# A change to a kernel

A Trainium2 kernel in raw Bass. Each change is traced through the code before it is run; then its result is given, and at the end why.

## The inputs

From the reference program:

~~~python
kernel_name = 'mk_seq_postln_d1_jaxref_r8_8f351b'
~~~

The reference program's inputs, by name, type and shape:

~~~text
L0_attn_x: float32 [8, 512, 128]
L0_attn_Wq: float32 [128, 1024]
L0_attn_Wk: float32 [128, 1024]
L0_attn_Wv: float32 [128, 1024]
L0_attn_Wo: float32 [1024, 128]
L0_attn_null_k: float32 [1, 16, 1, 64]
L0_attn_null_v: float32 [1, 16, 1, 64]
L0_attn_logit_scale: float32 [16]
L0_ffn_wg: float32 [32, 128]
L0_ffn_w1: float32 [32, 128, 128]
L0_ffn_w2: float32 [32, 128, 128]
L0_ffn_w3: float32 [32, 128, 128]
L0_ffn_sw1: float32 [128, 128]
L0_ffn_sw2: float32 [128, 128]
L0_ffn_sw3: float32 [128, 128]
~~~

## The kernel

This version passes the check below. Parts that the changes do not touch are left out, as marked.

~~~python
from contextlib import ExitStack
import concourse.bass as bass
from concourse import mybir
F32 = mybir.dt.float32
F16 = mybir.dt.float16
BF16 = mybir.dt.bfloat16
I32 = mybir.dt.int32
U32 = mybir.dt.uint32
ALU = mybir.AluOpType
ACT = mybir.ActivationFunctionType
AX = mybir.AxisListType.X
NB, T, C, H, D = 8, 512, 128, 16, 64
E, TOPK, NG = 32, 4, 8
N = NB * T
CAP = int(1.25 * N * TOPK / E)
NT = N // 128
ROW = 130
FAR = 1 << 20
EPS = 1e-5
NEG = -1e30
OFF = [0, 512, 1024, 896]
LEN = [512, 384, 256, 128]
SEGS = [(0, 512, [0]), (512, 512, [1, 3]), (1024, 256, [2])]
LM = 7
PBUF = 3
PSPLIT = 896
class Count:
    def __init__(self, sem):
        self.sem = sem
        self.n = 0
class Queue:
    def __init__(self):
        self.todo = []
        self.seen = {}
    def wait(self, *marks):
        for mark in marks:
            if mark is None:
                continue
            count, value = mark
            if self.seen.get(id(count), 0) < value:
                self.seen[id(count)] = value
                self.todo.append(lambda e, s=count.sem, v=value: e.wait_ge(s, v))
    def do(self, fn, count=None, by=1):
        if count is None:
            self.todo.append(fn)
            return None
        count.n += by
        self.todo.append(lambda e, s=count.sem: fn(e).then_inc(s, by))
        return (count, count.n)
    def dma(self, fn, count):
        return self.do(fn, count, 16)
    def emit(self, e):
        for fn in self.todo:
            fn(e)
def build(nc, x, Wq, Wk, Wv, Wo, null_k, null_v, logit_scale, wg, w1, w2, w3, sw1, sw2, sw3, out):
    ctx = ExitStack()
    with ctx:
        def sb(name, shape, dt):
            return ctx.enter_context(nc.sbuf_tensor(name, shape, dt))
        def count(name):
            return Count(ctx.enter_context(nc.semaphore(name)))
        xe = nc.dram_tensor("xe_rows", (E * CAP, ROW), F32, kind="Internal").ap()
        y4 = nc.dram_tensor("y_rows", (N * TOPK, C), F32, kind="Internal").ap()
        x1t_d = nc.dram_tensor("x1_t", (C, N), F32, kind="Internal").ap()
# ... lines 65 to 68 left out
        KH = sb("KH", [128, 2, 512], F16)
        KL = sb("KL", [128, 2, 512], F16)
        QH = sb("QH", [128, 2, 512], F16)
        QL = sb("QL", [128, 2, 512], F16)
        VH = sb("VH", [128, 2, 4, 4, 65], F16)
        VL = sb("VL", [128, 2, 4, 4, 64], F16)
        PF = sb("PF", [128, PBUF, 1280], F32)
        PH = sb("PH", [128, PBUF, 1280], F16)
        PL = sb("PL", [128, PBUF, 1280], F16)
        Y = sb("Y", [128, 2, 4, 256], F32)
        R = sb("R", [128, 2, 4, 16], F32)
        BIG = sb("BIG", [128, 2816], F32)
        YT = BIG[:, 0:1024].rearrange("p (a n) -> p a n", a=2)
        RT = sb("RT", [16, 512], F32)
        WQH = sb("WQH", [128, 1024], F16)
        WQL = sb("WQL", [128, 1024], F16)
        WKH = sb("WKH", [128, 1024], F16)
        WKL = sb("WKL", [128, 1024], F16)
        WVH = sb("WVH", [128, 1024], F16)
        WVL = sb("WVL", [128, 1024], F16)
        UH = sb("UH", [128, 16], F16)
        UL = sb("UL", [128, 16], F16)
        WO = sb("WO", [128, 8, 128], F32)
        NVO = sb("NVO", [16, 128], F32)
        WGT = sb("WGT", [128, 32], F32)
        SW = sb("SW", [128, 3, 128], F32)
        X = sb("X", [128, 4, 128], F32)
        XR = sb("XR", [128, 4, 128], F32)
        XH = sb("XH", [128, 2, 512], F16)
        XL = sb("XL", [128, 2, 512], F16)
        X1 = sb("X1", [128, NT, 128], F32)
        X1T = sb("X1T", [128, 512], F32)
        PAY = sb("PAY", [128, 4, 4, ROW], F32)
        M0 = sb("M0", [128, 512], F32)
        JUNK = sb("JUNK", [128, 2, 512], F16)
        IDF = sb("IDF", [128, 128], F32)
        ID16 = sb("ID16", [128, 128], F16)
        NID16 = sb("NID16", [128, 128], F16)
        LT = sb("LT", [128, 128], BF16)
        ONES = sb("ONES", [128, 128], BF16)
        NS = sb("NS", [128, 2, 4, 16], F32)
        MXV = sb("MXV", [128, 2, 4, 4], F32)
        MM = sb("MM", [128, 2, 4, 4], F32)
        NG16 = sb("NG16", [128, 2, 4, 4], F16)
        NMD = sb("NMD", [128, 2, 4, 4], F32)
        PN = sb("PN", [128, 3, 4, 4], F32)
        MROW = sb("MROW", [4, 512], F16)
        D4 = sb("D4", [128, 2, 4], F32)
        RD = sb("RD", [128, 2, 4], F32)
        XA = sb("XA", [128, 2, 4, 128], F32)
        ST6 = sb("ST6", [128, 4, 6], F32)
        MV = sb("MV", [128, 4, 2], F32)
        VE = sb("VE", [128, 4], F32)
        RS = sb("RS", [128, 4], F32)
        MHALF = sb("MHALF", [128, 4], F32)
        IO8 = sb("IO8", [128, 8, 4], F32)
        IO32 = sb("IO32", [128, 4, 32], F32)
        LG = sb("LG", [128, 4, 32], F32)
        LMX = sb("LMX", [128, 4], F32)
        EX = sb("EX", [128, 4, 32], F32)
        SM = sb("SM", [128, 4], F32)
        RSM = sb("RSM", [128, 4], F32)
        SC = sb("SC", [128, 4, 32], F32)
        GM = sb("GM", [128, 4, 8], F32)
        G8 = sb("G8", [128, 4, 8], F32)
        GI = sb("GI", [128, 4, 8], U32)
        GIF = sb("GIF", [128, 4, 4], F32)
        EQ = sb("EQ", [128, 4, 8, 4], F32)
        KEEP = sb("KEEP", [128, 4, 8], F32)
        KM1 = sb("KM1", [128, 4, 8], F32)
        MS1 = EX
        MS = sb("MS", [128, 4, 32], F32)
        V8 = sb("V8", [128, 4, 8], F32)
        I8 = sb("I8", [128, 4, 8], U32)
        IF = sb("IF", [128, 4, 4], F32)
        SW4 = sb("SW4", [128, 4], F32)
        SWE = sb("SWE", [128, 4], F32)
        RW = sb("RW", [128, 4], F32)
        OH = sb("OH", [128, 4, 4, 32], BF16)
        MASK = sb("MASK", [128, 4, 32], BF16)
        BASE = sb("BASE", [128, 2, 32], F32)
        POS = sb("POS", [128, 4, 32], F32)
        PO = sb("PO", [128, 4, 4, 32], F32)
        PK = sb("PK", [128, 4, 4], F32)
        OV = sb("OV", [128, 4, 4], F32)
        DF = sb("DF", [128, 4, 4], F32)
        DEST = sb("DEST", [128, 4, 4], I32)
        LS = sb("LS", [128, 3, 16], F32)
        SB2 = sb("SB2", [128, 2, 44], F32)
        PS = ctx.enter_context(nc.psum_tensor("PS", [128, 8, 512], F32))
        STG16 = BIG[0:16, 2560:2816]
        spare = BIG[:, 2048:2560]
        NKB, NVB = spare[:, 0:128], spare[:, 128:256]
        WGS = spare[0:32, 256:384]
        NKC = STG16[:, 0:256].rearrange("p (a b) -> p a b", a=2)
# ... lines 164 to 201 left out
        STG = X1[:, :, :].rearrange("p a b -> p (a b)")
# ... lines 203 to 224 left out
        def fill_rows(i):
            nonlocal filled
            sp.wait(fill)
            if i < E * CAP // 2048:
                filled = sp.dma(lambda e: e.dma_start(
                    xe[i * 2048:(i + 1) * 2048, :].rearrange("(p k) r -> p k r", p=128), pay_rows), c_fill)
            else:
                i -= E * CAP // 2048
                filled = sp.dma(lambda e: e.dma_start(
                    y4[i * 2048:(i + 1) * 2048, :].rearrange("(p k) r -> p k r", p=128), pay_rows[:, :, 0:128]), c_fill)
        MISC = PS[:, 7, :]
# ... lines 236 to 315 left out
        c_y = count("c_y")
# ... lines 317 to 323 left out
        mark = {}
        def get(key):
            return None if key[1] < 0 else mark[key]
        taken = False
        def pause(n):
            for _ in range(n):
                yield
        def take():
            nonlocal taken
            while taken:
                yield
            taken = True
        def release(*marks):
            nonlocal taken, misc_free
            taken = False
            misc_free = list(marks)
        def load_x(b):
            sp.wait(get(("xT_pe", b - 1)))
            x_ld[b] = sp.dma(lambda e: e.dma_start(X[:, :, :], x_b[b]), c_x)
# ... lines 343 to 374 left out
        def proj_qk(u, kind, pp):
            nonlocal pj_use
            b, g = divmod(u, 4)
            wh, wl, hi = (WKH, WKL, KH) if kind == "k" else (WQH, WQL, QH)
            cols = slice((2 * g + pp) * 128, (2 * g + pp + 1) * 128)
            k = pj_use % 2
            pj_use += 1
            pe.wait(*mark["xT", b], *weights[kind], *pj_free[k])
            for i, (ww, xx) in enumerate(((wh, XH), (wl, XH), (wh, XL))):
                a = pe.do(lambda e, ww=ww, xx=xx, i=i: e.matmul(PS[:, 5 + k, :], ww[:, cols], xx[:, b % 2, :],
                                                               start=(i == 0), stop=(i == 2)), c_pj)
            mark["pj"] = (k, a)
        def proj_qk_high(u, kind, pp):
            hi = KH if kind == "k" else QH
            k, a = mark["pj"]
            act.wait(a, get((kind + "dma", u - 1)))
            mark["hi"] = (k, act.do(lambda e: e.activation(hi[:, pp, :], PS[:, 5 + k, :], ACT.Copy), c_aj))
        def proj_qk_low(u, kind, pp):
            hi = KH if kind == "k" else QH
            k, h = mark["hi"]
            pe.wait(h)
            a = pe.do(lambda e: e.matmul(PS[:, 5 + k, :], NID16[:, :], hi[:, pp, :], start=False, stop=True,
                                         skip_group_check=True), c_pj)
            mark["lo"] = (k, h, a)
        def proj_qk_copy(u, kind, pp):
            hi, lo = (KH, KL) if kind == "k" else (QH, QL)
            k, h, a = mark["lo"]
            act.wait(a)
            l = act.do(lambda e: e.activation(lo[:, pp, :], PS[:, 5 + k, :], ACT.Copy), c_aj)
            pj_free[k] = (l,)
            if pp == 1:
                s = u % 4
                sp.wait(h, l, k2one, get(("st", 4 * (u - 4) + 3)))
                A, B = slice(0, 64), slice(64, 128)
                if kind == "k":
                    moves = ((K1, A, 0, KH, A), (K1, B, 0, KL, A), (K1, A, 1, KL, B), (K1, B, 1, KH, B),
                             (K2, A, 0, KH, A), (K2, B, 1, KH, B))
                    cc = c_k[s]
                else:
                    moves = ((Q1, A, 0, QH, A), (Q1, B, 0, QH, A), (Q1, A, 1, QH, B), (Q1, B, 1, QH, B),
                             (Q2, A, 0, QL, A), (Q2, B, 1, QL, B))
                    cc = c_q[s]
                for dst, dp, ab, src, sq in moves:
                    mark[kind + "dma", u] = sp.dma(lambda e, dst=dst, dp=dp, ab=ab, src=src, sq=sq: e.dma_start(
                        dst[dp, s, ab, :, :].rearrange("p a t -> p (a t)"),
                        src[sq, :, :].rearrange("p a t -> p (a t)")), cc)
        def proj_v(u, half):
# ... lines 422 to 427 left out
            for q in range(2):
                t = slice((2 * half + q) * 128, (2 * half + q + 1) * 128)
                for i, (xx, ww) in enumerate(((XH, WVH), (XH, WVL), (XL, WVH))):
                    a = pe.do(lambda e, q=q, t=t, xx=xx, ww=ww, i=i: e.matmul(
                        PS[:, 5 + k, q * 256:(q + 1) * 256], xx[:, b % 2, t], ww[:, cols],
                        start=(i == 0), stop=(i == 2)), c_pj)
            mark["vproj", u, half] = a
            vcopies.append((v_copy, (u, half, k, a)))
        def v_copy(u, half, k, a):
            src = PS[:, 5 + k, :].rearrange("p (q h d) -> p q h d", q=2, h=4)
            dst = VH[:, u % 2, 2 * half:2 * half + 2, :, 0:64]
            act.wait(a, get(("pv", 4 * (u - 2) + 3)))
            h = act.do(lambda e: e.activation(dst, src, ACT.Copy), c_aj)
            dve.wait(a, h)
            l = dve.do(lambda e: e.tensor_tensor(VL[:, u % 2, 2 * half:2 * half + 2, :, :], src, dst,
                                                 ALU.subtract), c_dj)
            mark["v", u, half] = (h, l)
            pj_free[k] = (h, l)
        mx_free = {0: None, 1: None}
        mx_use = 0
        ttrs = [None, None]
        def max_bank(n, part):
            nonlocal mx_use, ttrs
            u, j = divmod(n, 4)
            ab, pp = j % 2, j // 2
            s, bank = u % 4, 2 + mx_use % 2
            pe.wait(mx_free[mx_use % 2], mark["kdma", u], mark["qdma", u])
            tiles = ([(3, 0)], [(2, 0), (0, 384)], [(1, 0)])[part]
            for q, c0 in tiles:
                a = pe.do(lambda e, q=q, c0=c0: e.matmul(
                    PS[:, bank, c0:c0 + 128 * (q + 1)], Q1[:, s, ab, pp, q * 128:(q + 1) * 128],
                    K1[:, s, ab, pp, 0:128 * (q + 1)], start=True, stop=True), c_mx)
            dve.wait(a, consts, get(("mfin", u - 2)))
            for q, c0 in tiles:
                w = 128 * (q + 1)
                k = c_ttr.n % 2
                dve.wait(ttrs[0])
                t = dve.do(lambda e, q=q, c0=c0, w=w, k=k: e.tensor_tensor_reduce(
                    JUNK[:, k, 0:w], PS[:, bank, c0:c0 + w], M0[:, 512 - w:512], 1.0, -3e38,
                    ALU.add, ALU.max, MXV[:, u % 2, q, 2 * ab + pp:2 * ab + pp + 1]), c_ttr)
                ttrs = [ttrs[1], t]
            mx_free[mx_use % 2] = t
            mx_use += 1
            if part == 2:
                mark["max", n] = t
        def row_max(u):
            b, g = divmod(u, 4)
            s = u % 4
            ns = NS[:, b % 2, :, 4 * g:4 * g + 4].rearrange("p q (pp ab) -> p q ab pp", ab=2)
            four = lambda t: t[:, u % 2, :, :].rearrange("p q (ab pp) -> p q ab pp", ab=2)
            dve.wait(mark["max", 4 * u + 3], mark["ns", b])
            a = dve.do(lambda e: e.tensor_tensor(four(MM), four(MXV), ns, ALU.max), c_dr)
            mark["mfin", u] = a
            yield
            dve.wait(a, get(("mT", u - 2)))
            ng = dve.do(lambda e: e.tensor_scalar(NG16[:, u % 2, :, :], MM[:, u % 2, :, :], -1.0, None, ALU.mult), c_dr)
            yield
            dve.wait(ng, get(("pn", u - 2)))
            nm = dve.do(lambda e: e.tensor_tensor(four(NMD), four(NG16), ns, ALU.add), c_dr)
            yield
            yield from take()
            rows = MISC[0:4, 0:256].bitcast(F16)
            pe.wait(ng, *misc_free)
            for q in range(4):
                a = pe.do(lambda e, q=q: e.transpose(rows[:, q * 128:(q + 1) * 128], NG16[:, u % 2, q, :],
                                                     ID16[:, :]), c_pm)
            mark["mT", u] = a
            yield
            act.wait(a, get(("mdma", u - 1)))
            a = act.do(lambda e: e.activation(MROW[:, :], rows, ACT.Copy), c_am)
            release(a)
            sp.wait(a, k2one)
            for ab in range(2):
                for pp in range(2):
                    p = 64 * (1 - ab)
                    mark["mdma", u] = sp.dma(lambda e, ab=ab, pp=pp, p=p: e.dma_start(
                        Q2[p:p + 1, s, ab, pp, :], MROW[2 * ab + pp:2 * ab + pp + 1, :]), c_mrow)
            yield
            act.wait(nm, get(("y", 4 * (u - 3) + 3)))
            mark["pn", u] = act.do(lambda e: e.activation(PN[:, u % 3, :, :], NMD[:, u % 2, :, :], ACT.Exp), c_aj)
            yield
        st_free = {0: None, 1: None}
        st_use = 0
        def scores(n, seg):
            nonlocal st_use
            u, j = divmod(n, 4)
            ab, pp = j % 2, j // 2
            s, bank = u % 4, st_use % 2
            c0, w, keys = SEGS[seg]
            pe.wait(st_free[bank], mark["kdma", u], mark["qdma", u], mark["mdma", u])
            for i in keys:
                o = OFF[i] - c0
                for kk, qq, first in ((K1, Q1, True), (K2, Q2, False)):
                    a = pe.do(lambda e, i=i, o=o, kk=kk, qq=qq, first=first: e.matmul(
                        PS[:, bank, o:o + LEN[i]], kk[:, s, ab, pp, i * 128:(i + 1) * 128],
                        qq[:, s, ab, pp, i * 128:512], start=first, stop=not first), c_st)
            mark["st", n] = a
            act.wait(a, get(("hc", n - PBUF)), get(("lc", n - PBUF)), get(("lp", n - PBUF)))
            a = act.do(lambda e: e.activation(PF[:, n % PBUF, c0:c0 + w], PS[:, bank, 0:w], ACT.Exp), c_exp)
            st_free[bank] = a
            st_use += 1
            pool.wait(a)
            if seg == 1:
                d = PF[:, n % PBUF, 512:1280].rearrange("p (k c) -> p k c", k=2)[:, :, 0:128]
                mark["mask", n, 1] = pool.do(lambda e, d=d: e.affine_select(
                    out=d, in_=d, compare_op=ALU.is_ge, fill=0.0, base=0, pattern=[[0, 2], [1, 128]],
                    channel_multiplier=-1), c_mask)
            else:
                d = PF[:, n % PBUF, c0:c0 + 128]
                mark["mask", n, seg] = pool.do(lambda e, d=d: e.affine_select(
                    out=d, in_=d, compare_op=ALU.is_ge, fill=0.0, base=0, pattern=[[1, 128]],
                    channel_multiplier=-1), c_mask)
        def high_p(n):
            masks = [mark["mask", n, k] for k in range(3)]
            act.wait(*masks, get(("pv", n - PBUF)))
            mark["hc", n] = act.do(lambda e: e.activation(PH[:, n % PBUF, :], PF[:, n % PBUF, :], ACT.Copy), c_hc)
        def low_p(n):
            masks = [mark["mask", n, k] for k in range(3)]
            for eng, cc, c0, c1 in ((dve, c_lc, 0, PSPLIT), (pool, c_lp, PSPLIT, 1280)):
                eng.wait(*masks, mark["hc", n], get(("pv", n - PBUF)))
                a = eng.do(lambda e, c0=c0, c1=c1: e.tensor_tensor(
                    PL[:, n % PBUF, c0:c1], PF[:, n % PBUF, c0:c1], PH[:, n % PBUF, c0:c1], ALU.subtract), cc)
                mark["lc" if eng is dve else "lp", n] = a
        def values(n, qs):
            u, j = divmod(n, 4)
            ab, pp = j % 2, j // 2
            h = 2 * pp + ab
            bank = 4
            pe.wait(mark["hc", n], mark["lc", n], mark["lp", n], *mark["v", u, 0], *mark["v", u, 1], get(("y", n - 1)))
            for q in qs:
                for i in range(q + 1):
                    c0 = OFF[i] + 128 * (q - i)
                    p, vs = slice(c0, c0 + 128), u % 2
                    pe.do(lambda e, q=q, i=i, p=p, vs=vs: e.matmul(
                        PS[:, bank, q * 65:q * 65 + 65], PH[:, n % PBUF, p], VH[:, vs, i, h, :],
                        start=(i == 0), stop=False))
                    pe.do(lambda e, q=q, i=i, p=p, vs=vs: e.matmul(
                        PS[:, bank, q * 65:q * 65 + 64], PH[:, n % PBUF, p], VL[:, vs, i, h, :],
                        start=False, stop=False))
                    a = pe.do(lambda e, q=q, i=i, p=p, vs=vs: e.matmul(
                        PS[:, bank, q * 65:q * 65 + 65], PL[:, n % PBUF, p], VH[:, vs, i, h, :],
                        start=False, stop=(i == q)), c_pv)
            mark["pv", n] = a
        def take_y(n):
            u, j = divmod(n, 4)
            b, g = divmod(u, 4)
            ab, pp = j % 2, j // 2
            col, h = 2 * ab + pp, 2 * pp + ab
            acc = PS[:, 4, 0:260].rearrange("p (q d) -> p q d", q=4)
            pn = PN[:, u % 3, :, col]
            dve.wait(mark["pv", n], mark["pn", u], get(("rd", n - 2)))
            a = dve.do(lambda e: e.tensor_tensor(D4[:, n % 2, :], acc[:, :, 64], pn, ALU.add), c_y)
            yield
            dve.wait(a, get(("y", n - 2)))
            a = dve.do(lambda e: e.reciprocal(RD[:, n % 2, :], D4[:, n % 2, :]), c_y)
            mark["rd", n] = a
            yield
            dve.wait(a, get(("yT", u - 2)), get(("rT", b - 2)))
            mark["r", b] = dve.do(lambda e: e.tensor_tensor(R[:, b % 2, :, 4 * g + h], RD[:, n % 2, :], pn, ALU.mult), c_y)
            mark["y", n] = dve.do(lambda e: e.tensor_tensor(
                Y[:, u % 2, :, h * 64:(h + 1) * 64], acc[:, :, 0:64],
                RD[:, n % 2, :].unsqueeze(2).broadcast_to((128, 4, 64)), ALU.mult), c_y)
            yield
        def reload_x(b):
            sp.wait(get(("xa0", b - 1)))
            mark["xr", b] = sp.dma(lambda e: e.dma_start(XR[:, :, :], x_b[b]), c_xr)
        def unit_out(u):
            b, g = divmod(u, 4)
            s = b % 2
            for pp in range(2):
                yield from take()
                pe.wait(mark["y", 4 * u + 3], *misc_free)
                for q in range(4):
                    a = pe.do(lambda e, q=q, pp=pp: e.transpose(MISC[:, q * 128:(q + 1) * 128],
                                                         Y[:, u % 2, q, pp * 128:(pp + 1) * 128], IDF[:, :]), c_pm)
                mark["yT", u] = a
                yield
                act.wait(a, get(("wo", u - 1)))
                a = act.do(lambda e, pp=pp: e.activation(YT[:, pp, :], MISC, ACT.Copy), c_am)
                release(a)
                yield
            if g == 3:
                yield from take()
                pe.wait(mark["r", b], *misc_free)
                for q in range(4):
                    a = pe.do(lambda e, q=q: e.transpose(MISC[0:16, q * 128:(q + 1) * 128], R[:, s, q, :],
                                                         IDF[:, :]), c_pm)
                mark["rT", b] = a
                yield
                act.wait(a, get(("wo", u - 4)))
                a = act.do(lambda e: e.activation(RT[:, :], MISC[0:16, :], ACT.Copy), c_am)
                release(a)
                yield
            yield from take()
            pe.wait(nvo, l_wo, *misc_free)
            for q in range(4):
                o, t = MISC[:, q * 128:(q + 1) * 128], slice(q * 128, (q + 1) * 128)
                pe.do(lambda e, o=o, t=t: e.matmul(o, YT[:, 0, t], WO[:, 2 * g, :], start=True, stop=False))
                a = pe.do(lambda e, o=o, t=t: e.matmul(o, YT[:, 1, t], WO[:, 2 * g + 1, :],
                                                       start=False, stop=(g < 3)), c_pm)
                if g == 3:
                    a = pe.do(lambda e, o=o, t=t: e.matmul(o, RT[:, t], NVO[:, :], start=False, stop=True), c_pm)
                if q == 1:
                    yield
            mark["wo", u] = a
            yield
            dve.wait(a, mark["xr", b], get(("x1", b - 2)), get(("xa", u - 1)))
            a = dve.do(lambda e: e.tensor_tensor(
                XA[:, s, :, :].rearrange("p q c -> p (q c)"), MISC,
                (XR[:, :, :] if g == 0 else XA[:, s, :, :]).rearrange("p q c -> p (q c)"), ALU.add), c_dm)
            mark["xa", u] = a
            if g == 0:
                mark["xa0", b] = a
            release(a)
            yield
        def finish(b):
            s = b % 2
            def step(fn, *waits, cc=None):
                dve.wait(*waits)
                return dve.do(fn, cc or c_dv)
            while ("xa", 4 * b + 3) not in mark:
                yield
# ... lines 650 to 656 left out
            pool.wait(a, mark["xa", 4 * b + 3])
            a = pool.do(lambda e: e.tensor_scalar(VE[:, :], MV[:, :, 1], EPS, None, ALU.add), c_pg)
            pool.wait(a)
            rs = pool.do(lambda e: e.tensor_tensor(RS[:, :], VE[:, :], MHALF[:, :], ALU.pow), c_pg)
            yield from pause(6)
            for q in range(4):
                a = step(lambda e, q=q: e.tensor_scalar(
                    X1[:, 4 * b + q, :], XA[:, s, q, :], MV[:, q, 0:1], RS[:, q:q + 1], ALU.subtract, ALU.mult),
                    rs, *stage_free)
            mark["x1", b] = x1 = a
            yield from pause(3)
            yield from take()
            pe.wait(x1, *misc_free)
            for q in range(4):
                a = pe.do(lambda e, q=q: e.transpose(MISC[:, q * 128:(q + 1) * 128], X1[:, 4 * b + q, :],
                                                     IDF[:, :]), c_pm)
            mark["xT1", b] = a
            yield from pause(2)
            act.wait(a, get(("gate", b - 1)), get(("xts", b - 1)))
            a = act.do(lambda e: e.activation(X1T[:, :], MISC, ACT.Copy), c_am)
            release(a)
            sp.wait(a)
            mark["xts", b] = sp.dma(lambda e: e.dma_start(x1t_d[:, b * 512:(b + 1) * 512], X1T[:, :]), c_xts)
            yield from pause(2)
            yield from take()
            pe.wait(a, wgt, *misc_free)
            for q in range(4):
                g = pe.do(lambda e, q=q: e.matmul(MISC[:, q * 32:(q + 1) * 32], X1T[:, q * 128:(q + 1) * 128],
                                                  WGT[:, :], start=True, stop=True), c_pm)
            mark["gate", b] = g
            yield from pause(2)
            a = step(lambda e: e.tensor_copy(LG[:, :, :].rearrange("p q e -> p (q e)"), MISC[:, 0:128]),
                     g, get(("ex", b - 1)), cc=c_dm)
# ... lines 690 to 693 left out
            a = step(lambda e: e.tensor_tensor(LG[:, :, :], LG[:, :, :],
                                               LMX[:, :].unsqueeze(2).broadcast_to((128, 4, 32)), ALU.subtract), a)
            act.wait(a)
            ex = act.do(lambda e: e.activation(EX[:, :, :], LG[:, :, :], ACT.Exp), c_aj)
            mark["ex", b] = ex
            yield
            a = step(lambda e: e.tensor_reduce(SM[:, :], EX[:, :, :], AX, ALU.add), ex)
            yield
            a = step(lambda e: e.reciprocal(RSM[:, :], SM[:, :]), a)
            yield
            a = step(lambda e: e.tensor_tensor(SC[:, :, :], EX[:, :, :],
                                               RSM[:, :].unsqueeze(2).broadcast_to((128, 4, 32)), ALU.mult), a)
            yield
            a = step(lambda e: e.tensor_reduce(
# ... lines 708 to 710 left out
            for q in range(4):
                a = step(lambda e, q=q: e.max(G8[:, q, :], GM[:, q, :]), a if q == 0 else None)
            yield
            for q in range(4):
                a = step(lambda e, q=q: e.max_index(GI[:, q, :], G8[:, q, :], GM[:, q, :]), a if q == 0 else None)
            yield
            a = step(lambda e: e.tensor_copy(GIF[:, :, :], GI[:, :, 0:4]), a)
            yield
            for q in range(4):
                a = step(lambda e, q=q: e.tensor_tensor(
                    EQ[:, q, :, :], IO8[:, :, :], GIF[:, q, :].unsqueeze(1).broadcast_to((128, 8, 4)),
                    ALU.is_equal), a if q == 0 else None)
            yield
            a = step(lambda e: e.tensor_reduce(KEEP[:, :, :].rearrange("p q g -> p (q g)"),
                                               EQ[:, :, :, :].rearrange("p q g k -> p (q g) k"), AX, ALU.add), a)
            yield
            g4 = lambda t: t[:, :, :].rearrange("p q (g i) -> p (q g) i", i=4)
            b4 = lambda t: t[:, :, :].rearrange("p q g -> p (q g)").unsqueeze(2).broadcast_to((128, 32, 4))
            step(lambda e: e.tensor_scalar(KM1[:, :, :], KEEP[:, :, :], -1.0, None, ALU.add), a)
            a = step(lambda e: e.tensor_tensor(g4(MS1), g4(SC), b4(KEEP), ALU.mult))
            yield
            a = step(lambda e: e.tensor_tensor(g4(MS), g4(MS1), b4(KM1), ALU.add), a)
            yield
            for q in range(4):
                a = step(lambda e, q=q: e.max(V8[:, q, :], MS[:, q, :]), a if q == 0 else None)
            yield
            v8 = a
# ... lines 738 to 755 left out
            def mask_of(e, q):
                with nc.allow_low_precision(reason="sums of four zeros and ones, at most 1"):
                    return e.tensor_reduce(MASK[:, q, :], OH[:, q, :, :].rearrange("p k e -> p e k"), AX, ALU.add)
# ... lines 759 to 765 left out
            for q in range(4):
                for r in range(q + 1):
                    a = pe.do(lambda e, q=q, r=r: e.matmul(
                        MISC[:, q * 32:(q + 1) * 32], LT[:, :] if r == q else ONES[:, :], MASK[:, r, :],
                        start=(r == 0), stop=(r == q)), c_pm)
            for r in range(4):
                a = pe.do(lambda e, r=r: e.matmul(MISC[:, 128:160], ONES[:, :], MASK[:, r, :],
                                                  start=(r == 0), stop=(r == 3)), c_pm)
            mark["pos", b] = a
            yield from pause(2)
            base = BASE[:, b % 2, :]
            p = step(lambda e: e.tensor_tensor(
                POS[:, :, :], MISC[:, 0:128].rearrange("p (q e) -> p q e", q=4),
                base.unsqueeze(1).broadcast_to((128, 4, 32)), ALU.add), a, mark.get("base"), cc=c_dm)
            a = step(lambda e: e.tensor_tensor(BASE[:, (b + 1) % 2, :], MISC[:, 128:160], base, ALU.add), cc=c_dm)
            mark["base"] = a
            release(a)
            yield
            for q in range(4):
                a = step(lambda e, q=q: e.tensor_tensor(
                    PO[:, q, :, :], OH[:, q, :, :], POS[:, q, :].unsqueeze(1).broadcast_to((128, 4, 32)),
                    ALU.mult), p if q == 0 else None)
                if q % 2:
                    yield
            a = step(lambda e: e.tensor_reduce(PK[:, :, :].rearrange("p q k -> p (q k)"),
                                               PO[:, :, :, :].rearrange("p q k e -> p (q k) e"), AX, ALU.add), a)
            yield
            step(lambda e: e.tensor_scalar(DF[:, :, :], IF[:, :, :], float(CAP), None, ALU.mult), a)
            a = step(lambda e: e.tensor_scalar(OV[:, :, :], PK[:, :, :], float(CAP), float(FAR), ALU.is_ge, ALU.mult))
            yield
            a = step(lambda e: e.tensor_tensor(DF[:, :, :], DF[:, :, :], PK[:, :, :], ALU.add), a)
            yield
            a = step(lambda e: e.tensor_tensor(DF[:, :, :], DF[:, :, :], OV[:, :, :], ALU.add), a)
            yield
            while left or ready:
                scatter()
            mark["dest", b] = step(lambda e: e.tensor_copy(DEST[:, :, :], DF[:, :, :]), a, get(("scat", b - 1)), filled)
            mark["payw", b] = step(lambda e: e.tensor_tensor(
                PAY[:, :, :, 129], V8[:, :, 0:4], RW[:, :].unsqueeze(2).broadcast_to((128, 4, 4)), ALU.mult), w)
            yield
            act.wait(get(("scat", b - 1)), filled, x1)
            pool.wait(get(("scat", b - 1)), filled)
            for q in range(4):
                t = 4 * b + q
                mark["payx", b, q] = act.do(lambda e, q=q, t=t: e.activation(
                    PAY[:, q, :, 0:128], X1[:, t, :].unsqueeze(1).broadcast_to((128, 4, 128)), ACT.Copy), c_aj)
                mark["payi", b, q] = pool.do(lambda e, q=q, t=t: e.iota(
                    PAY[:, q, :, 128:129].bitcast(I32), pattern=[[1, 4], [0, 1]], base=t * 512,
# ... lines 814 to 819 left out
        def scatter():
            if not left and ready:
                b = ready.pop(0)
                left.extend((b, q, k) for q in range(4) for k in range(4))
            if not left:
                return
            b, q, k = left.pop(0)
            pool.wait(mark["dest", b], mark["payw", b], mark["payx", b, q], mark["payi", b, q], filled)
            mark["scat", b] = pool.dma(lambda e: e.indirect_dma_start(
                out=xe[:, :], out_offset=bass.IndirectOffsetOnAxis(ap=DEST[:, q, k:k + 1], axis=0),
                in_=PAY[:, q, k, :], in_offset=None, bounds_check=E * CAP - 1, oob_is_err=False), c_sc)
            mark["scats", b] = mark.get(("scats", b), 0) + 1
        c_xts = count("c_xts")
        todo = {}
        def at(ms, fn, *args):
            todo.setdefault(ms, []).append((fn, args))
        for b in range(NB):
            o = 16 * b
# ... lines 838 to 852 left out
        NH = 16 * NB
        slow, quick, ys, outq = [], [], [], []
        def tick(gens):
            while gens:
                try:
                    next(gens[0])
                    return True
                except StopIteration:
                    gens.pop(0)
            return False
        def drain(gens):
            while gens:
                for g in (quick, outq, slow):
                    tick(g)
        for ms in range(-17, NH + 3):
            mine = todo.pop(ms, [])
            live, mlive = 0 <= ms < NH, 0 <= ms + LM < NH
            vlive, plive = 0 <= ms - 2 < NH, 0 <= ms - 1 < NH
            pick = lambda *fns: [t for t in mine if t[0] in fns]
            def run(jobs):
                for fn, args in jobs:
                    fn(*args)
            qk, vv = pick(proj_qk), pick(proj_v)
            vc, vcopies = vcopies, []
            run(pick(load_x, reload_x, fill_rows))
            if (ms + LM - 4) % 4 == 0 and 0 <= (ms + LM - 4) // 4 < 4 * NB:
                drain(quick)
                quick.append(row_max((ms + LM - 4) // 4))
            for fn, args in pick(x_transpose, null_scores):
                quick.append(fn(*args))
            if 0 <= ms - 3 < NH:
                ys.append(take_y(ms - 3))
            if live:
                scores(ms, 0)
            tick(ys)
            if mlive:
                max_bank(ms + LM, 0)
            run(vc)
            if plive:
                high_p(ms - 1)
            run(qk)
            tick(ys)
            tick(quick)
            if live:
                scores(ms, 1)
            for fn, args in qk:
                proj_qk_high(*args)
            while tick(ys):
                pass
            if mlive:
                max_bank(ms + LM, 1)
            tick(outq)
            if plive:
                low_p(ms - 1)
            tick(quick)
            tick(slow)
            if live:
                scores(ms, 2)
            tick(slow)
            if vlive:
                values(ms - 2, (0, 1))
            tick(outq)
            tick(quick)
            for fn, args in qk:
                proj_qk_low(*args)
            if mlive:
                max_bank(ms + LM, 2)
            tick(slow)
            if vlive:
                values(ms - 2, (2,))
            tick(outq)
            tick(quick)
            run(vv)
            for fn, args in qk:
                proj_qk_copy(*args)
            if vlive:
                values(ms - 2, (3,))
            tick(slow)
            if ms - 3 >= 0 and (ms - 3) % 4 == 3:
                u = (ms - 3) // 4
                outq.append(unit_out(u))
                if u % 4 == 3:
                    slow.append(finish(u // 4))
            scatter()
            if ms % 2:
                scatter()
        drain(outq)
        drain(slow)
        while left or ready:
            scatter()
        assert not todo
        ph1 = K1[:, :, :, :, :].rearrange("p a b c d -> p (a b c d)").bitcast(F32)
        X1TA = K2[:, :, :, :, :].rearrange("p a b c d -> p (a b c d)").bitcast(F32)
        HZ = Q1[:, :, :, :, :].rearrange("p a b c d -> p (a b c d)").bitcast(F32)
        ph2 = Q2[:, :, :, :, :].rearrange("p a b c d -> p (a b c d)").bitcast(F32)
        EW = ph1[:, 0:1536].rearrange("p (s w n) -> p s w n", s=4, w=3)
        HS = ph1[:, 1536:2816].rearrange("p (s n) -> p s n", s=2)
        OUT = BIG[:, 0:2560].rearrange("p (s k n) -> p s k n", s=4, k=5)
        XE = ph2[:, 0:3900].rearrange("p (s k r) -> p s k r", s=6, k=5)
        XET = PF[:, 0:2, 0:640]
        SIL = Y[:, :, :, :].rearrange("p s a b -> p s (a b)")
# ... lines 954 to 958 left out
        def load_w(e_):
            s = e_ % 4
            sp.wait(get(("o_pe", e_ - 4)), *att_done)
            for i, w in enumerate((w1, w3, w2)):
                ew_ld[e_] = sp.dma(lambda e, i=i, w=w: e.dma_start(EW[:, s, i, :], w[e_]), c_w[s])
# ... lines 964 to 976 left out
        for ch in range(8):
            t = slice(ch * 512, (ch + 1) * 512)
            b1, b3 = ch % 2, 2 + ch % 2
            pe.wait(l_xa, l_sw, *att_done, st_free[0], st_free[1], mx_free[0], mx_free[1], *pj_free[0],
                    *pj_free[1], zt.get(ch - 2))
            pe.do(lambda e, t=t, b1=b1: e.matmul(PS[:, b1, :], SW[:, 0, :], X1TA[:, t], start=True, stop=True), c_ph)
            a = pe.do(lambda e, t=t, b3=b3: e.matmul(PS[:, b3, :], SW[:, 1, :], X1TA[:, t], start=True, stop=True), c_ph)
            act.wait(a, zt.get(ch - 2))
            s = act.do(lambda e, ch=ch, b1=b1: e.activation(SIL[:, ch % 2, 0:512], PS[:, b1, :], ACT.Silu), c_as)
            dve.wait(a, s)
            zt[ch] = dve.do(lambda e, ch=ch, t=t, b3=b3: e.tensor_tensor(HZ[:, t], PS[:, b3, :], SIL[:, ch % 2, 0:512],
                                                                         ALU.mult), c_dh)
        c_pz = count("c_pz")
        c_dz = count("c_dz")
        z = {}
        for b in range(NB):
            bank = 4 + b % 2
            pe.wait(zt[7], z.get(b - 2))
            for q in range(4):
                t = 4 * b + q
                a = pe.do(lambda e, q=q, t=t, bank=bank: e.matmul(
                    PS[:, bank, q * 128:(q + 1) * 128], HZ[:, t * 128:(t + 1) * 128], SW[:, 2, :],
                    start=True, stop=True), c_pz)
            dve.wait(a, *(mark["payx", b, q] for q in range(4)), mark["xT1", b])
            x1b = X1[:, 4 * b:4 * b + 4, :].rearrange("p q c -> p (q c)")
            z[b] = dve.do(lambda e, bank=bank, x1b=x1b: e.tensor_tensor(x1b, PS[:, bank, :], x1b, ALU.add), c_dz)
        xe_e = xe.rearrange("(e p k) r -> e p k r", e=E, k=5)
        m2 = {}
        g2 = m2.get
        def load_rows(e_):
            s = e_ % 6
            sp.wait(mark["scat", NB - 1], g2(("scat", e_ - 6)), g2(("tr", e_ - 6)), g2(("out", e_ - 6)))
            m2["xe", e_] = sp.dma(lambda e: e.dma_start(XE[:, s, :, :], xe_e[e_]), c_xe[s])
        def turn(e_):
            s = e_ % 6
            pe.wait(m2["xe", e_], g2(("xet", e_ - 1)), zt[7], z[6], z[7], *misc_free)
            for k in range(5):
                o = PS[:, 0, k * 128:(k + 1) * 128] if k < 3 else PS[:, 1, (k - 3) * 128:(k - 2) * 128]
                a = pe.do(lambda e, k=k, o=o: e.transpose(o, XE[:, s, k, 0:128], IDF[:, :]), c_pt)
            m2["tr", e_] = a
            dve.wait(a, g2(("h", e_ - 2)))
            dve.do(lambda e: e.tensor_copy(XET[:, e_ % 2, 0:384], PS[:, 0, 0:384]), c_dt)
            m2["xet", e_] = dve.do(lambda e: e.tensor_copy(XET[:, e_ % 2, 384:640], PS[:, 1, 0:256]), c_dt)
        def hidden(e_):
            s = e_ % 4
            pe.wait(ew_ld[e_], m2["xet", e_], g2(("sil", e_ - 1)), g2(("hs", e_ - 1)))
            for w, bank in ((0, 2), (1, 4)):
                for hf in range(2):
                    a = pe.do(lambda e, w=w, bank=bank, hf=hf: e.matmul(
                        PS[:, bank + hf, 0:320], EW[:, s, w, :], XET[:, e_ % 2, hf * 320:(hf + 1) * 320],
                        start=True, stop=True), c_ph)
            m2["h", e_] = a
            sil = SIL[:, e_ % 2, 0:640].rearrange("p (a n) -> p a n", a=2)
            act.wait(a, g2(("hs", e_ - 2)))
            m2["sil", e_] = act.do(lambda e: e.activation(sil, PS[:, 2:4, 0:320], ACT.Silu), c_as)
            dve.wait(a, m2["sil", e_], g2(("o_pe", e_ - 2)))
            m2["hs", e_] = dve.do(lambda e: e.tensor_tensor(
                HS[:, e_ % 2, :].rearrange("p (a n) -> p a n", a=2), PS[:, 4:6, 0:320], sil, ALU.mult), c_dh)
        def outs(e_):
            s = e_ % 4
            pe.wait(m2["hs", e_], g2(("out", e_ - 1)))
            for k in range(5):
                o = PS[:, 6, k * 128:(k + 1) * 128] if k < 3 else PS[:, 7, (k - 3) * 128:(k - 2) * 128]
                a = pe.do(lambda e, k=k, o=o: e.matmul(o, HS[:, e_ % 2, k * 128:(k + 1) * 128], EW[:, s, 2, :],
                                                       start=True, stop=True), c_po)
# ... lines 1042 to 1076 left out
        BUF = [X1TA[:, 0:2048], X1TA[:, 2048:4096], ph2[:, 0:2048], ph2[:, 2048:4096]]
        ACC = PF[:, :, 0:1024].rearrange("p s (a n) -> p s a n", a=2)
# ... lines 1079 to 1082 left out
        def load_y(b):
            sp.wait(*(m2["scat", E - 1 - i] for i in range(4)), m2["out", E - 1], zt[7], g3(("add", b - 4)))
            m3["ld", b] = sp.dma(lambda e: e.dma_start(
                BUF[b % 4].rearrange("p (q f) -> p q f", q=4), y4_b[b]), c_y4[b % 4])
# ... lines 1087 to 1089 left out
        OT = flat32(PH, 1024).rearrange("p (s q c) -> p s q c", s=2, q=4)
        PR = flat32(PL, 1024).rearrange("p (s q c) -> p s q c", s=2, q=4)
        def stats(k2):
            sbx = SB2[:, k2, :]
            return (sbx[:, 0:24].rearrange("p (q s) -> p q s", q=4), sbx[:, 24:32].rearrange("p (q s) -> p q s", q=4),
                    sbx[:, 32:36], sbx[:, 36:40], sbx[:, 40:44])
        def add_up(b):
# ... lines 1097 to 1100 left out
            st, mv, ve, rs, nb_ = stats(k2)
            pool.wait(m3["ld", b], g3(("add", b - 2)), m2["hs", E - 1])
            pair = pool.do(lambda e: e.tensor_tensor(PR[:, k2, :, :], yk[:, :, 2, :], yk[:, :, 3, :], ALU.add), c_pf)
            dve.wait(m3["ld", b], g3(("x2", b - 2)), m2["h", E - 1])
# ... lines 1105 to 1144 left out
        def _(e):
            pe.emit(e)
        @block.scalar
        def _(e):
            act.emit(e)
        @block.vector
        def _(e):
            dve.emit(e)
        @block.gpsimd
        def _(e):
            pool.emit(e)
        @block.sync
        def _(e):
            sp.emit(e)
_INS = ['L0_attn_x', 'L0_attn_Wq', 'L0_attn_Wk', 'L0_attn_Wv', 'L0_attn_Wo', 'L0_attn_null_k', 'L0_attn_null_v',
        'L0_attn_logit_scale', 'L0_ffn_wg', 'L0_ffn_w1', 'L0_ffn_w2', 'L0_ffn_w3', 'L0_ffn_sw1', 'L0_ffn_sw2',
        'L0_ffn_sw3']
def kernel(**inputs):
# ... lines 1163 to 1168 left out
    for name in _INS:
        a = _np.ascontiguousarray(inputs[name])
        arrays[f"in_{name}_dram"] = a
        args.append(nc.dram_tensor(f"in_{name}_dram", a.shape, _mybir.dt.from_np(a.dtype), kind="ExternalInput").ap())
    args.append(nc.dram_tensor("out_0_dram", (8, 512, 128), _mybir.dt.float32, kind="ExternalOutput").ap())
# ... lines 1174 to 1177 left out
~~~

## The check

Each version is built for the chip and then run in the instruction-level simulator with its race detector on. The run must end, and the outputs must be finite and agree with the reference within bounds. A version can fail by a data race, a semaphore race, a deadlock, NaN or inf, wrong values, a read of memory that it has not written, or a refusal by the build. The simulator fills memory that was never written with NaN and refuses most reads of bytes that still belong to an earlier tile.

## Change 1, to the kernel above

~~~diff
--- before.py
+++ after.py
@@ -484,7 +484,7 @@
             yield
             dve.wait(ng, get(("pn", u - 2)))
             nm = dve.do(lambda e: e.tensor_tensor(four(NMD), four(NG16), ns, ALU.add), c_dr)
-            yield
+            yield from pause(2)
             yield from take()
             rows = MISC[0:4, 0:256].bitcast(F16)
             pe.wait(ng, *misc_free)
@@ -548,24 +548,27 @@
                 a = eng.do(lambda e, c0=c0, c1=c1: e.tensor_tensor(
                     PL[:, n % PBUF, c0:c1], PF[:, n % PBUF, c0:c1], PH[:, n % PBUF, c0:c1], ALU.subtract), cc)
                 mark["lc" if eng is dve else "lp", n] = a
+        def pv_place(n, q):
+            return q if n % 2 == 0 or q == 3 else 4 + q
         def values(n, qs):
             u, j = divmod(n, 4)
             ab, pp = j % 2, j // 2
             h = 2 * pp + ab
-            bank = 4
-            pe.wait(mark["hc", n], mark["lc", n], mark["lp", n], *mark["v", u, 0], *mark["v", u, 1], get(("y", n - 1)))
+            pe.wait(mark["hc", n], mark["lc", n], mark["lp", n], *mark["v", u, 0], *mark["v", u, 1],
+                    get(("y", n - 1 if 3 in qs else n - 2)))
             for q in qs:
+                o = pv_place(n, q) * 65
                 for i in range(q + 1):
                     c0 = OFF[i] + 128 * (q - i)
                     p, vs = slice(c0, c0 + 128), u % 2
-                    pe.do(lambda e, q=q, i=i, p=p, vs=vs: e.matmul(
-                        PS[:, bank, q * 65:q * 65 + 65], PH[:, n % PBUF, p], VH[:, vs, i, h, :],
+                    pe.do(lambda e, o=o, i=i, p=p, vs=vs: e.matmul(
+                        PS[:, 4, o:o + 65], PH[:, n % PBUF, p], VH[:, vs, i, h, :],
                         start=(i == 0), stop=False))
-                    pe.do(lambda e, q=q, i=i, p=p, vs=vs: e.matmul(
-                        PS[:, bank, q * 65:q * 65 + 64], PH[:, n % PBUF, p], VL[:, vs, i, h, :],
+                    pe.do(lambda e, o=o, i=i, p=p, vs=vs: e.matmul(
+                        PS[:, 4, o:o + 64], PH[:, n % PBUF, p], VL[:, vs, i, h, :],
                         start=False, stop=False))
-                    a = pe.do(lambda e, q=q, i=i, p=p, vs=vs: e.matmul(
-                        PS[:, bank, q * 65:q * 65 + 65], PL[:, n % PBUF, p], VH[:, vs, i, h, :],
+                    a = pe.do(lambda e, q=q, o=o, i=i, p=p, vs=vs: e.matmul(
+                        PS[:, 4, o:o + 65], PL[:, n % PBUF, p], VH[:, vs, i, h, :],
                         start=False, stop=(i == q)), c_pv)
             mark["pv", n] = a
         def take_y(n):
@@ -573,20 +576,24 @@
             b, g = divmod(u, 4)
             ab, pp = j % 2, j // 2
             col, h = 2 * ab + pp, 2 * pp + ab
-            acc = PS[:, 4, 0:260].rearrange("p (q d) -> p q d", q=4)
+            places = PS[:, 4, 0:455].rearrange("p (q d) -> p q d", q=7)
+            parts = ((0, 4, 0),) if n % 2 == 0 else ((3, 4, 0), (0, 3, 4))
             pn = PN[:, u % 3, :, col]
             dve.wait(mark["pv", n], mark["pn", u], get(("rd", n - 2)))
-            a = dve.do(lambda e: e.tensor_tensor(D4[:, n % 2, :], acc[:, :, 64], pn, ALU.add), c_y)
+            for q0, q1, o in parts:
+                a = dve.do(lambda e, q0=q0, q1=q1, o=o: e.tensor_tensor(
+                    D4[:, n % 2, q0:q1], places[:, o + q0:o + q1, 64], pn[:, q0:q1], ALU.add), c_y)
             yield
             dve.wait(a, get(("y", n - 2)))
             a = dve.do(lambda e: e.reciprocal(RD[:, n % 2, :], D4[:, n % 2, :]), c_y)
             mark["rd", n] = a
             yield
             dve.wait(a, get(("yT", u - 2)), get(("rT", b - 2)))
+            for q0, q1, o in parts:
+                mark["y", n] = dve.do(lambda e, q0=q0, q1=q1, o=o: e.tensor_tensor(
+                    Y[:, u % 2, q0:q1, h * 64:(h + 1) * 64], places[:, o + q0:o + q1, 0:64],
+                    RD[:, n % 2, q0:q1].unsqueeze(2).broadcast_to((128, q1 - q0, 64)), ALU.mult), c_y)
             mark["r", b] = dve.do(lambda e: e.tensor_tensor(R[:, b % 2, :, 4 * g + h], RD[:, n % 2, :], pn, ALU.mult), c_y)
-            mark["y", n] = dve.do(lambda e: e.tensor_tensor(
-                Y[:, u % 2, :, h * 64:(h + 1) * 64], acc[:, :, 0:64],
-                RD[:, n % 2, :].unsqueeze(2).broadcast_to((128, 4, 64)), ALU.mult), c_y)
             yield
         def reload_x(b):
             sp.wait(get(("xa0", b - 1)))
@@ -605,7 +612,7 @@
                 act.wait(a, get(("wo", u - 1)))
                 a = act.do(lambda e, pp=pp: e.activation(YT[:, pp, :], MISC, ACT.Copy), c_am)
                 release(a)
-                yield
+                yield from pause(2)
             if g == 3:
                 yield from take()
                 pe.wait(mark["r", b], *misc_free)
@@ -617,7 +624,7 @@
                 act.wait(a, get(("wo", u - 4)))
                 a = act.do(lambda e: e.activation(RT[:, :], MISC[0:16, :], ACT.Copy), c_am)
                 release(a)
-                yield
+                yield from pause(2)
             yield from take()
             pe.wait(nvo, l_wo, *misc_free)
             for q in range(4):
@@ -884,23 +891,23 @@
                 ys.append(take_y(ms - 3))
             if live:
                 scores(ms, 0)
-            tick(ys)
             if mlive:
                 max_bank(ms + LM, 0)
+            tick(ys)
             run(vc)
             if plive:
                 high_p(ms - 1)
             run(qk)
-            tick(ys)
             tick(quick)
             if live:
                 scores(ms, 1)
             for fn, args in qk:
                 proj_qk_high(*args)
+            tick(ys)
+            if mlive:
+                max_bank(ms + LM, 1)
             while tick(ys):
                 pass
-            if mlive:
-                max_bank(ms + LM, 1)
             tick(outq)
             if plive:
                 low_p(ms - 1)
@@ -913,10 +920,10 @@
                 values(ms - 2, (0, 1))
             tick(outq)
             tick(quick)
+            if mlive:
+                max_bank(ms + LM, 2)
             for fn, args in qk:
                 proj_qk_low(*args)
-            if mlive:
-                max_bank(ms + LM, 2)
             tick(slow)
             if vlive:
                 values(ms - 2, (2,))
~~~

### Trace

1. The hunks, in order.
   - `row_max`: one `yield` after `nm` becomes `pause(2)`.
   - `values`: `pv_place` maps (n, q) to one of seven 65-column places in PSUM bank 4. The wait is on y(n-1) only when 3 is in `qs`, otherwise on y(n-2).
   - `take_y`: reads through `places`, in one part for even n and two for odd n. The Y multiplies now precede the R multiply. Touches D4, RD, R, Y, `c_y`.
   - `unit_out`: two `yield`s become `pause(2)`.
   - Main loop: the take_y ticks move after `max_bank(...,0)` and around `max_bank(...,1)`. `max_bank(...,2)` moves before `proj_qk_low`.

2. Pause in `row_max`. Could scores(4u) look up `mark["mdma", u]` before it exists? `row_max(u)` is appended at ms = 4u-3, and `quick` is ticked four times per ms, so twelve ticks come before ms = 4u. The generator needs about six: mfin, ng, nm, a pause, the transposes, then the copy and DMAs. Short holds of MISC by other generators leave room. Closed for the printed part; the length of x_transpose is left out.

3. Column arithmetic.
   - Even n: q = 0..3 at 0, 65, 130, 195.
   - Odd n: q = 0, 1, 2 at 260, 325, 390, and q = 3 at 195.
   - The last column used is 454, so the 0:455 view with seven places is exact, and 455 fp32 fit the 512-column bank.
   - Readers: even reads `places[:, 0:4]`; odd reads `places[:, 3:4]` and `places[:, 4:7]`.
   - D4, pn and RD use q0:q1 consistently, and `broadcast_to((128, q1 - q0, 64))` matches shapes (128,1,64) and (128,3,64).
   
   Values land where they are read.

4. Accumulation bits. Does `start=(i == 0)` of n = 5 in bank 4 damage n = 4's sums? The Trainium skill's PSUM page says the first matmul of a group clears has_written over the whole bank but leaves the data. Each q group runs to `stop=(i == q)` before another starts, and n = 4's groups are all complete when n = 5 begins. No later matmul adds to those places. Closed.

5. Byte overlap between n and n-1. The only shared place is 3, and `get(("y", n - 1 if 3 in qs else n - 2))` makes the q = 3 call wait for y(n-1). Places 0..2 or 4..6 were last read by take_y(n-2), which the earlier calls wait for. `mark["y", n]` is the last Y part. `c_y` rises in order on one strict-FIFO engine, so its value covers both parts and the D4 reads. No bytes overlap unordered.

6. Bank overlap between n and n-1. Bytes are disjoint, but is the bank? All seven places are in `PS[:, 4, ...]` on all 128 partitions. The PSUM page says a TensorE write and a VectorE read in the same bank and quadrant collide even at disjoint columns, with no arbitration in hardware. So something must order take_y(n-1)'s reads against PE's values(n, (0,1)). Take n = 5, ms = 7.
   - DVE at ms 7: ttr of max_bank(14, 0), D4 sum of n = 4 (reads bank 4), reciprocal, ttr of max_bank(14, 1), then the Y multiply reading bank 4, then R.
   - PE at ms 7: scores(7,0), max_bank(14,0), scores(7,1), max_bank(14,1), scores(7,2), then values(5,(0,1)) writing columns 260..389.

7. Which PE waits before that write reach the DVE reads?
   - `mark["lc", 5]` comes from low_p(5) at ms 6, ahead of take_y(4) on DVE.
   - y(3) is earlier still.
   - max_bank part 1 waits for the bank's previous user, part 2 of ms 6. Part 0 waits for part 1 of ms 6. Both precede take_y(4).
   - scores waits `st_free`, an ACT exp. That ACT op waits for hc, lc and lp of n-3 (low_p(4) among them), all ahead of take_y(4).
   - The v marks of this u are earlier copies.
   
   None reaches the D4 sum or the Y multiply of n = 4. The old code closed it with `get(("y", n - 1))` on every call.

8. Can a DVE-side wait order it the other way? take_y(4) waits pv(4), pn(1), rd(2), y(2), and yT/rT where present. ttr of max_bank(14,1) waits a PE matmul issued before values(5,(0,1)). None waits for values(5,...). So neither order holds: the bank 4 write of n = 5 and the bank 4 reads of n = 4 are unordered.

9. Other trips. At n = 0, `get` returns None for negative keys and no reader exists. At n = 1 (ms 3), take_y(0) reads places 0..3 while values(1,(0,1)) writes 260..389 with no y wait (y(-1) is None). Here the v marks and lc(1) are again older than take_y(0), so the exposure starts at n = 1. It recurs to n = 127. `values(n, (2,))` has the same wait; max_bank part 2 ahead of it adds only the ttr of part 0, which is before the D4 read.

10. The reordered R multiply. Does RD get overwritten early, now that y is marked before R? reciprocal(n) also waits `a` on `c_y`, whose value exceeds R's of n-2. Covered. PN: ACT's Exp for u waits y(4(u-3)+3), which no longer covers R's read of pn. It also waits `nm`, issued at about ms 4u-3, after take_y(4u-8) on DVE has waited for a higher `c_y`. R's read is thereby complete. `unit_out` waits `mark["r", b]` separately. Closed.

11. Pauses in `unit_out`. It takes about ten ticks, or thirteen for g = 3, at three per ms. yT(u-2) is marked by about its fourth tick from ms 4u-2 and is needed at ms 4u+3. The backlog of a few ticks fits. `finish` spins on `("xa", 4 * b + 3) not in mark`, so its start may slide without a missing key.

12. Queue order and deadlock. max_bank part 2 waits for part 0's ttr, which on DVE precedes the take_y work. The q = 3 call waits y(n-1), whose producers need pv(n-1), issued in the previous ms. `proj_qk_low` waits only ACT. No cycle. proj_v and x_transpose are partly left out, and nothing here rests on them.

13. Weighing. Addresses, counts and values hold up. The one fault is the PE write into bank 4 beside the DVE read of it, from n = 1 on. It is unordered by any wait, though an actual overlap depends on timing. The forecast is a bank conflict reported as a race. The doubt is whether disjoint columns are caught and whether the timing separates the accesses.

Verdict before the run: it fails with a data race (chance of passing: 36 in 100).

### Result

The version failed with a data race.

~~~text
PsumBankConflict: PSUM bank conflict (core 0): DVE READ(PS) and the earlier PE WRITE(PS) both use PSUM bank 4, partitions 0-31, and nothing orders them: the earlier instruction is PE instruction #260 and engine DVE is only synchronized with PE instructions through #239.
Prior Instruction I-413 :  PE Matmult out=[dt.float32@PS_set+2373:[[4096, 128], [1, 65]]] in=[dt.float16@VH_set+325:[[2080, 128], [1, 65]], dt.float16@PH_set+1792:[[3840, 128], [1, 128]]] start_tensor_calc=False stop_tensor_calc=False tile_size=(128, 128) tile_position=(0, 0) 
Current Instruction I-13493 : DVE TensorTensor wait:S[c_y]>=2 out=[dt.float32@Y_set:[[2048, 128], [256, 4], [1, 64]]] in=[dt.float32@PS_set+2048:[[4096, 128], [65, 4], [1, 64]], dt.float32@RD_set:[[8, 128], [1, 4], [0, 64]]] op=AluOpType.mult  update:S[c_y]++1
~~~

## Why change 1 failed

Another version passed the same check. Against the failing version (the hunks that bear on the fault; 3 others are left out):

~~~diff
--- before.py
+++ after.py
@@ -548,16 +548,14 @@
                 a = eng.do(lambda e, c0=c0, c1=c1: e.tensor_tensor(
                     PL[:, n % PBUF, c0:c1], PF[:, n % PBUF, c0:c1], PH[:, n % PBUF, c0:c1], ALU.subtract), cc)
                 mark["lc" if eng is dve else "lp", n] = a
-        def pv_place(n, q):
-            return q if n % 2 == 0 or q == 3 else 4 + q
         def values(n, qs):
             u, j = divmod(n, 4)
             ab, pp = j % 2, j // 2
             h = 2 * pp + ab
             pe.wait(mark["hc", n], mark["lc", n], mark["lp", n], *mark["v", u, 0], *mark["v", u, 1],
-                    get(("y", n - 1 if 3 in qs else n - 2)))
+                    get(("y", n - 1)))
             for q in qs:
-                o = pv_place(n, q) * 65
+                o = q * 65
                 for i in range(q + 1):
                     c0 = OFF[i] + 128 * (q - i)
                     p, vs = slice(c0, c0 + 128), u % 2
@@ -576,23 +574,19 @@
             b, g = divmod(u, 4)
             ab, pp = j % 2, j // 2
             col, h = 2 * ab + pp, 2 * pp + ab
-            places = PS[:, 4, 0:455].rearrange("p (q d) -> p q d", q=7)
-            parts = ((0, 4, 0),) if n % 2 == 0 else ((3, 4, 0), (0, 3, 4))
+            acc = PS[:, 4, 0:260].rearrange("p (q d) -> p q d", q=4)
             pn = PN[:, u % 3, :, col]
             dve.wait(mark["pv", n], mark["pn", u], get(("rd", n - 2)))
-            for q0, q1, o in parts:
-                a = dve.do(lambda e, q0=q0, q1=q1, o=o: e.tensor_tensor(
-                    D4[:, n % 2, q0:q1], places[:, o + q0:o + q1, 64], pn[:, q0:q1], ALU.add), c_y)
+            a = dve.do(lambda e: e.tensor_tensor(D4[:, n % 2, :], acc[:, :, 64], pn, ALU.add), c_y)
             yield
             dve.wait(a, get(("y", n - 2)))
             a = dve.do(lambda e: e.reciprocal(RD[:, n % 2, :], D4[:, n % 2, :]), c_y)
             mark["rd", n] = a
             yield
             dve.wait(a, get(("yT", u - 2)), get(("rT", b - 2)))
-            for q0, q1, o in parts:
-                mark["y", n] = dve.do(lambda e, q0=q0, q1=q1, o=o: e.tensor_tensor(
-                    Y[:, u % 2, q0:q1, h * 64:(h + 1) * 64], places[:, o + q0:o + q1, 0:64],
-                    RD[:, n % 2, q0:q1].unsqueeze(2).broadcast_to((128, q1 - q0, 64)), ALU.mult), c_y)
+            mark["y", n] = dve.do(lambda e: e.tensor_tensor(
+                Y[:, u % 2, :, h * 64:(h + 1) * 64], acc[:, :, 0:64],
+                RD[:, n % 2, :].unsqueeze(2).broadcast_to((128, 4, 64)), ALU.mult), c_y)
             mark["r", b] = dve.do(lambda e: e.tensor_tensor(R[:, b % 2, :, 4 * g + h], RD[:, n % 2, :], pn, ALU.mult), c_y)
             yield
         def reload_x(b):
~~~

The message names both sides. PE wrote at `PS_set+2373`. Bank 4 starts at 2048, so the column is 325, place 5, which belongs to odd n and q = 1. `PH_set+1792` is 1280 + 512, and `VH_set+325` is i = 1, h = 1, so this is `values(1, (0, 1))`. DVE read `PS_set+2048` as four runs of 64, stride 65, waiting `c_y>=2`. That is the Y multiply of `take_y(0)`, after the D4 sum (1) and the reciprocal (2).

At ms 3 the changed wait `get(("y", n - 1 if 3 in qs else n - 2))` gives y(-1), hence None, so PE may write before y(0). DVE has waited for pv(0) and for the `max_bank` matmuls ahead of it in its queue, all issued on PE before that write ("only synchronized with PE instructions through #239"), while the write is #260. `pv_place` separates the bytes, but places 0 to 6 all lie in `PS[:, 4, ...]`.

The deciding rule, in the message and the Trainium skill's PSUM page, is that a PE write and a DVE read of one bank and quadrant need ordering even at disjoint columns. The earlier kernel had it through `get(("y", n - 1))` on every call. The repair restores that line, which is the cure; with it the extra places serve no purpose and are removed. By that page a chip would be harmed when the accesses coincide: an error and corrupted reads. Not run.

The trace in hindsight. The forecast was right. Steps 6 to 8 decided it: same bank, disjoint columns, no wait either way. Step 9 placed the first exposure at n = 1 in ms 3, which is exactly the reported pair.

Step 7's "None reaches the D4 sum or the Y multiply of n = 4" was argued without `pj_free` and `misc_free`. Both can carry DVE marks, and part of the job schedule is left out. Step 9's "It recurs to n = 127" is therefore unproved for every trip, though n = 1 suffices.

The result settles the doubt in step 13 whether disjoint columns are caught. Steps 2 and 11 rested partly on estimated backlog; the printed hunks do not show whether the repaired version keeps those pauses.

To carry over. When a change splits a PSUM accumulator into alternating column ranges and relaxes the reader-to-writer wait, check whether the ranges still share a bank and quadrant. If they do, the PE write and the DVE read must still be ordered.
